# A change to a kernel

A Trainium2 kernel in raw Bass. Each change is traced through the code before it is run; then its result is given, and at the end why.

## The inputs

From the reference program:

~~~python
kernel_name = 'mk_xattn_ffn_d1_seqx_r8_850fe9'
~~~

The reference program's inputs, by name, type and shape:

~~~text
x: float32 [32, 64, 128]
ctx_1024: float32 [32, 64, 128]
mask_BxS2_ff1: float32 [32, 64]
L0_xattn_Wq: float32 [8, 128, 128]
L0_xattn_Wk: float32 [8, 128, 128]
L0_xattn_Wv: float32 [8, 128, 128]
L0_xattn_Wo: float32 [1024, 128]
L0_xattn_W1: float32 [128, 256]
L0_xattn_b1: float32 [256]
L0_xattn_W2: float32 [256, 128]
L0_xattn_b2: float32 [128]
L0_xattn_gamma: float32 [2]
L0_xattn_beta: float32 [2]
L0_ffn_router_w: float32 [16, 128]
L0_ffn_bias: float32 [16]
L0_ffn_gate_w: float32 [16, 128, 128]
L0_ffn_up_w: float32 [16, 128, 128]
L0_ffn_down_w: float32 [16, 128, 128]
L0_ffn_sh_gate_w: float32 [128, 256]
L0_ffn_sh_up_w: float32 [128, 256]
L0_ffn_sh_down_w: float32 [256, 128]
~~~

## The kernel

This version passes the check below. Parts that the changes do not touch are left out, as marked.

~~~python
from contextlib import ExitStack
import concourse.bass as bass
import concourse.mybir as mybir
import numpy as np
F32 = mybir.dt.float32
F32R = mybir.dt.float32r
ALU = mybir.AluOpType
ACT = mybir.ActivationFunctionType
AX = mybir.AxisListType
P = 128
NB, SEQ = 32, 64
T = NB * SEQ
NT = T // P
CH = 4
TPC = NT // CH
CW = T // CH
# ... lines 17 to 30 left out
LAG = 4
STEPS = 2 * CH
FEW = 2 * STEPS
def build(nc, x, ctx_in, mask, wq, wk, wv, wo, w1, b1, w2, b2, gamma, beta,
          router_w, bias, gate_w, up_w, down_w, sh_gate, sh_up, sh_down, out):
    es = ExitStack()
    with es:
# ... lines 38 to 40 left out
        def sem(name):
            return es.enter_context(nc.semaphore(name))
        x_all = sb("x_all", [P, NT, P])
        ctx_all = sb("ctx_all", [P, NT, P])
        mask_row = sb("mask_row", [P, T])
        mask_add = sb("mask_add", [P, CW])
# ... lines 47 to 63 left out
        xnT_hi, xnT_lo = sb("xnT_hi", [P, CW], F32R), sb("xnT_lo", [P, CW], F32R)
        cT_hi, cT_lo = sb("cT_hi", [P, CW], F32R), sb("cT_lo", [P, CW], F32R)
        cT_m = sb("cT_m", [P, CW + SEQ])
# ... lines 67 to 75 left out
        x1_T = sb("x1_T", [P, CW])
        hid = sb("hid", [P, NF, CW])
        z = x1_b2
        xm_T = sb("xm_T", [P, CW])
        y = x2 = ctx_all
        x_beta = x_all
        mT_hi, mT_lo = sb("mT_hi", [P, T], F32R), sb("mT_lo", [P, T], F32R)
        logits = sb("logits", [P, NT, NE])
# ... lines 84 to 95 left out
        comb = [wqk_in[:].rearrange("p a h k -> p (a h k)"), wvo_in[:].rearrange("p a h k -> p (a h k)")]
        wT_flat = wT[:].rearrange("p a h k -> p (a h k)").rearrange("p (n t) -> p n t", t=CW)
        silu, s_u, act = ([wT_flat[:, 2 * a + i, :] for i in range(2)] for a in range(3))
        act_hi = [w[:].rearrange("p h k -> p (h k)")[:, i * CW:(i + 1) * CW] for w in (qk_hi, qk_lo) for i in range(2)]
        act_lo = [w[:, i * CW:(i + 1) * CW] for w in (vo_hi, vo_lo) for i in range(2)]
        comb_dram = nc.dram_tensor("comb_dram", [2, P, P], F32, kind="Internal").ap()
        BATCH = [(0, NT // 2), (NT // 2, NT // 2)]
        lower = sb("lower", [P, NG, NG])
        top8 = sb("top8", [P, NT, 8])
        w_sum = sb("w_sum", [P, NT])
        w_inv = sb("w_inv", [P, NT])
        comb_w = sb("comb_w", [P, NT, NE])
        comb_T = sb("comb_T", [P, len(BATCH), P])
        q_flat = q_T[:].rearrange("p b h s -> p (b h s)")
        class Scratch:
            def __init__(self, b):
                self.n = n = BATCH[b][1]
                room, at = ((comb[0], 0), (q_flat, 0))[b]
# ... lines 114 to 123 left out
        bank = [es.enter_context(nc.psum_tensor(f"bank{i}", [P, CW], F32)) for i in range(8)]
# ... lines 125 to 138 left out
        wT_done = [sem(f"wT_done{i}") for i in range(3)]
        fold_done = sem("fold_done")
        fold_hi, fold_lo = sem("fold_hi"), sem("fold_lo")
        stat_ready = [sem(f"stat_ready{i}") for i in range(4)]
        mean_var_ready = [sem(f"mean_var_ready{i}") for i in range(4)]
        var_ready = [sem(f"var_ready{i}") for i in range(4)]
        rstd_step = [sem(f"rstd_step{i}") for i in range(4)]
        rstd_ready = [sem(f"rstd_ready{i}") for i in range(4)]
        norm_ready = [sem(f"norm_ready{i}") for i in range(4)]
# ... lines 148 to 157 stand in the diff
        xm_full, mT_lo_ready = sem("xm_full"), sem("mT_lo_ready")
        logits_full, logits_ready = sem("logits_full"), sem("logits_ready")
        x1_b2_ready, x_beta_ready = sem("x1_b2_ready"), sem("x_beta_ready")
        mT_hi_ready, xm_T_ready = sem("mT_hi_ready"), sem("xm_T_ready")
        sigmoid_ready, route_step, route_done = sem("sigmoid_ready"), sem("route_step"), sem("route_done")
# ... lines 163 to 169 stand in the diff
        acc_copied = [sem(f"acc_copied{i}") for i in range(CH)]
        out_turned, out_ready, stored = sem("out_turned"), sem("out_ready"), sem("stored")
        fold_bank = [bank[6], bank[7], bank[3], bank[4]]
        USES = 2 + NH + 2 * TPC
        per_slot = USES // 3
        assert USES % 3 == 0
        QUERY, VALUE = 2, 2 + NH
        def nth_use(c, k):
# ... lines 178 to 183 stand in the diff
            return isinstance(j, int) and j == 0
        def weighted(n):
            return not (isinstance(n, int) and n < FEW and FIRST[n][0] < NSH)
        def weighed_count(n):
            return n + 1 - (sum(not weighted(m) for m in range(n + 1)) if isinstance(n, int) else NSH * CH)
        POSTS = 4
        def post_count(c, k):
            return c * POSTS + k
        xm_bank = [work[2] if c == CH - 2 else post_bank for c in range(CH)]
# ... lines 193 to 198 left out
        def _(sp):
# ... lines 200 to 224 left out
            for b, (t0, tn) in enumerate(BATCH):
                sp.wait_ge(comb_T_ready, b + 1)
                sp.dma_start(rows[t0 * NE:(t0 + tn) * NE], comb_T[0:tn * NE, b, :]).then_inc(comb_stored, 16)
                sp.wait_ge(comb_stored, 16 * (b + 1))
                for i in range(b, 2):
                    sp.dma_start(comb[i][:, t0 * P:(t0 + tn) * P].rearrange("p (t n) -> p t n", n=P),
                                 to_all(i, t0, tn)).then_inc(comb_loaded[i], 16)
            def load_combine(j, i, used):
                sp.wait_ge(weighed_ready, used)
                sp.dma_start(comb[i].rearrange("p (t n) -> p t n", n=P),
                             to_all(j * 2 + (i - NSH), 0, NT)).then_inc(comb_loaded[i], 16)
            for i in range(2):
                load_combine(2, i, weighed_count(FIRST.index((2 + i, CH - 1))))
# ... lines 238 to 240 left out
            for c in range(CH):
                sp.wait_ge(out_ready, c + 1)
                sp.dma_start(out_t[:, c * TPC:(c + 1) * TPC, :],
                             x2[:, c * TPC:(c + 1) * TPC, :]).then_inc(stored, 16)
            sp.wait_ge(stored, 16 * CH)
        @block.gpsimd
        def _(pool):
            def inverse_root(n, c):
                pool.wait_ge(var_ready[n], c + 1)
                if n in (1, 2):
                    pool.tensor_tensor(rstd[n][:], var_eps[n][:], neg_half[:], ALU.pow).then_inc(rstd_step[n], 1)
                    pool.wait_ge(rstd_step[n], c + 1)
                    pool.tensor_scalar(rstd_g[n][:], rstd[n][:], gam[:, n - 1:n], None,
                                       ALU.mult).then_inc(rstd_ready[n], 1)
                else:
                    pool.tensor_tensor(rstd[n][:], var_eps[n][:], neg_half[:], ALU.pow).then_inc(rstd_ready[n], 1)
            def subtract_max(c, p):
                i = (c * TPC + p) % SRING
                pool.wait_ge(max_ready, c * TPC + (p + 1))
                pool.tensor_tensor(sc_m[i][:], sc_m[i][:],
                                   nmax[i][:].rearrange("p (b h) -> p b h", h=HP).unsqueeze(3)
                                   .to_broadcast([P, 2, HP, SEQ]), ALU.add).then_inc(sub_ready, 1)
            def normalise_probs(c, p):
                i = (c * TPC + p) % SRING
                pool.wait_ge(rsum_ready, c * TPC + (p + 1))
                if not (c == 0 and p < 2):
                    pool.wait_ge(t_full, c * TPC + (p - 1))
                pool.tensor_tensor(prob[p % 2][:].rearrange("p h b t -> p b h t"), sc_m[i][:],
                                   rsum[i][:].rearrange("p (b h) -> p b h", h=HP).unsqueeze(3)
                                   .to_broadcast([P, 2, HP, SEQ]), ALU.mult).then_inc(prob_ready, 1)
            def add_b2(c):
                pool.wait_ge(norm_ready[1], c + 1)
                if c:
                    pool.wait_ge(norm_ready[2], c)
                pool.tensor_tensor(x1_b2[:], x1[:], b2_beta[:].unsqueeze(1).to_broadcast([P, TPC, P]),
                                   ALU.add).then_inc(x1_b2_ready, 1)
# ... lines 277 to 286 left out
            inverse_root(0, 0)
            pool.memset(small_T[:], 0.0).then_inc(small_zero, 1)
            pool.memset(cT_m[:, CW:], 0.0)
# ... lines 290 to 299 left out
            def split_lo(part, e, slot):
                a, b = (0, 2 * P) if part == "gu" else (2 * P, 3 * P)
                hi, lo = (gu_hi_ready, gu_lo_ready) if part == "gu" else (dn_hi_ready, dn_lo_ready)
                pool.wait_ge(hi, e + 1)
                pool.tensor_tensor(we_lo[slot][:, a:b], w_exp[:, bass.ds(e, 1), a:b].rearrange("p e n -> p (e n)"),
                                   we_hi[slot][:, a:b].bitcast(F32), ALU.subtract).then_inc(lo, 1)
            for c in range(CH + 1):
# ... lines 307 to 309 left out
                if before:
                    inverse_root(2, c - 2)
                if last and now:
                    add_beta(c - 1)
                if before and now:
                    for part in ("gu", "dn"):
                        split_lo(part, c - 2, c - 2)
                if c == CH:
                    for part in ("gu", "dn"):
                        split_lo(part, 2, 2)
                    add_beta(CH - 1)
                if before and now:
                    inverse_root(3, c - 2)
                if now:
                    subtract_max(c, 0)
                if last:
                    inverse_root(1, c - 1)
# ... lines 327 to 330 left out
                if last:
                    add_b2(c - 1)
                if c + 1 < CH:
                    inverse_root(0, c + 1)
# ... lines 335 to 338 left out
            def weigh(j, k):
                n = j * STEPS + k
                i, c = (FIRST if early(j) else LATER)[k]
                pool.wait_ge(s_u_ready, n + 1)
                pool.wait_ge(act_lo_ready, n - 1)
                if early(j):
                    i -= NSH
                    if c == 0:
                        pool.wait_ge(comb_loaded[i], 16)
                    elif c >= CH // 2 and i == 0:
                        pool.wait_ge(first_ready, c - CH // 2 + 1)
                    elif c == CH // 2:
                        pool.wait_ge(comb_loaded[i], 32)
                elif c == 0:
                    pool.wait_ge(comb_loaded[i], (j + i) * 16)
                pool.tensor_tensor(act[k % 2], s_u[k % 2], comb[i][:, c * CW:(c + 1) * CW], ALU.mult).then_inc(weighed_ready, 1)
            def experts(j, last):
                for k in range(STEPS):
                    if k == 0:
                        split_lo("gu", j * 2 + 1, 1)
                    if k == 3:
                        split_lo("dn", j * 2, 0)
                    if k == 4 and not last:
# ... lines 362 to 368 stand in the diff
                    pool.wait_ge(act_lo_ready, k)
                pool.wait_ge(act_hi_ready, k + 1)
                pool.tensor_tensor(act_lo[k % 4], act[k % 2], act_hi[k % 4].bitcast(F32),
                                   ALU.subtract).then_inc(act_lo_ready, 1)
            def mT_low(c):
                pool.wait_ge(mT_hi_ready, c + 1)
                pool.tensor_tensor(mT_lo[:, bass.ts(c, CW)], xm_T[:], mT_hi[:, bass.ts(c, CW)].bitcast(F32),
# ... lines 376 to 397 stand in the diff
        @block.scalar
        def _(a):
            a.dma_start(wqk_in[:, 0], wq.rearrange("h d k -> d h k")).then_inc(ld_wq, 16)
            a.dma_start(wqk_in[:, 1], wk.rearrange("h d k -> d h k")).then_inc(ld_wk, 16)
            def xnT_high(c):
                a.wait_ge(work_full[0], nth_use(c, 0))
                if c:
                    a.wait_ge(work_full[(VALUE - 1) % 3], nth_use(c - 1, VALUE - 1))
                a.copy(xnT_hi[:], work[0][:]).then_inc(xnT_hi_ready, 1)
            def cT_high(c):
# ... lines 408 to 410 left out
                a.copy(cT_hi[:], work[1][:]).then_inc(cT_hi_ready, 1)
# ... lines 412 to 426 left out
            def exponent(c, p):
                a.wait_ge(sub_ready, c * TPC + (p + 1))
                i = (c * TPC + p) % SRING
                a.activation(sc_m[i][:], sc_m[i][:], ACT.Exp).then_inc(exp_ready, 1)
# ... lines 431 to 439 left out
            def turn_x1(c):
                a.wait_ge(post_full, c * POSTS + 1)
                a.activation(x1_T[:], post_bank[:], ACT.Identity, bias=bet[:, 0:1]).then_inc(post_free, 1)
            def hidden(c, j):
                a.wait_ge(post_full, c * POSTS + (2 + j))
                a.activation(hid[:, j, :], post_bank[:], ACT.Relu,
                             bias=small_T[:, NE + j:NE + j + 1]).then_inc(post_free, 1)
            def xm_high(c):
                a.wait_ge(xm_full, c + 1)
                if c:
                    a.wait_ge(mT_lo_ready, c)
                    a.wait_ge(logits_full, c)
                a.copy(xm_T[:], xm_bank[c][:]).then_inc(xm_T_ready, 1)
                a.wait_ge(xm_T_ready, c + 1)
                a.copy(mT_hi[:, bass.ts(c, CW)], xm_T[:]).then_inc(mT_hi_ready, 1)
            def fold_high(i):
                a.wait_ge(fold_done, i + 1)
                hi, half = (qk_hi, qk_hi, vo_hi, vo_hi)[i], i % 2
                dst = hi[:, half * HP:(half + 1) * HP, :].rearrange("p h d -> p (h d)") if i < 2 else \
                    hi[:, half * CW:(half + 1) * CW]
                a.copy(dst, fold_bank[i][:]).then_inc(fold_hi, 1)
            def router_sigmoid(b):
                t0, tn = BATCH[b]
                a.wait_ge(logits_ready, (t0 + tn) // TPC)
                if b == 0:
                    a.activation(scratch[b].score, logits[:, t0:t0 + tn, :], ACT.Exp, scale=-1.0).then_inc(sigmoid_ready, 1)
                else:
                    a.activation(scratch[b].score, logits[:, t0:t0 + tn, :], ACT.Sigmoid).then_inc(sigmoid_ready, 1)
            def split_hi(part, e, slot):
                a0, b0 = (0, 2 * P) if part == "gu" else (2 * P, 3 * P)
                hi = gu_hi_ready if part == "gu" else dn_hi_ready
                a.copy(we_hi[slot][:, a0:b0],
                       w_exp[:, bass.ds(e, 1), a0:b0].rearrange("p e n -> p (e n)")).then_inc(hi, 1)
# ... lines 473 to 477 left out
            for c in range(CH + 1):
# ... lines 479 to 495 left out
                if c == CH:
                    for part in ("gu", "dn"):
                        split_hi(part, 3, 3)
# ... lines 499 to 508 left out
                if before:
                    xm_high(c - 2)
# ... lines 511 to 514 left out
                if c == CH - 1:
                    router_sigmoid(0)
                if c == 1:
                    a.wait_ge(ld_vec, 64)
                if last:
                    turn_x1(c - 1)
                spread(c, 0)
                exponent(c, 2)
                if last:
                    hidden(c - 1, 0)
                value(c, 2)
                if last:
                    hidden(c - 1, 1)
# ... lines 528 to 530 left out
                if c:
                    if c == 1:
                        a.wait_ge(ld_exp, 6 * 16)
                    for part in ("gu", "dn"):
                        split_hi(part, c - 1, c - 1)
            def gate(j, k):
                n = j * STEPS + k
                a.wait_ge(h_full, n + 1)
                if not (early(j) and k < 2):
                    a.wait_ge(s_u_ready, n - 1)
                a.activation(silu[k % 2], h_bank[k % 2][:], ACT.Silu).then_inc(silu_ready, 1)
            def act_high(j, k):
                n = j * STEPS + k
                if weighted(n):
                    a.wait_ge(weighed_ready, weighed_count(n))
                else:
                    a.wait_ge(s_u_ready, n + 1)
                if not (early(j) and k < 4):
                    a.wait_ge(down_full, n - 3)
                a.copy(act_hi[k % 4], act[k % 2]).then_inc(act_hi_ready, 1)
            def experts(j, last):
                for k in range(STEPS):
                    if k == 0:
                        a.wait_ge(u_full, j * STEPS)
                        split_hi("gu", j * 2 + 1, 1)
                    if k == 3:
                        a.wait_ge(down_full, j * STEPS - 1)
                        split_hi("dn", j * 2, 0)
                    if k == 4 and not last:
                        a.wait_ge(u_full, j * STEPS + CH)
                        split_hi("gu", j * 2 + 2, 0)
                    if k == 5:
                        a.wait_ge(down_full, j * STEPS)
                        split_hi("dn", j * 2 + 1, 1)
                    gate(j, k)
                    act_high(j, k - 1)
# ... lines 567 to 597 stand in the diff
            act_high(NX // 2, -1)
            for c in range(0, CH, 2):
                a.wait_ge(down_full, NX * CH - CH + c + 1)
                a.copy(q_flat[:, c * CW:(c + 1) * CW], acc[c][:]).then_inc(acc_copied[c], 1)
        @block.vector
        def _(v):
            def statistics(n, c, src):
                for t in range(TPC):
                    last = v.bn_stats(stat[n][:, t, :], src[:, t, :])
                last.then_inc(stat_ready[n], 1)
                v.wait_ge(stat_ready[n], c + 1)
                for t in range(TPC):
                    last = v.bn_aggr(mean_var[n][:, t, :], stat[n][:, t, :])
                last.then_inc(mean_var_ready[n], 1)
                v.wait_ge(mean_var_ready[n], c + 1)
                v.tensor_scalar(var_eps[n][:], mean_var[n][:, :, 1], EPS_ATTN if n in (1, 2) else EPS_IN, None,
                                ALU.add).then_inc(var_ready[n], 1)
            def normalise(n, c, src):
                v.wait_ge(rstd_ready[n], c + 1)
                by = rstd_g if n in (1, 2) else rstd
                for t in range(TPC):
                    last = v.tensor_scalar(cen[n][:, t, :], src[:, t, :], mean_var[n][:, t, 0:1], by[n][:, t:t + 1],
                                           ALU.subtract, ALU.mult)
                last.then_inc(norm_ready[n], 1)
            def tokens(t, c):
                return t[:, c * TPC:(c + 1) * TPC, :]
            def residual(c):
                normalise(2, c, z)
                v.wait_ge(norm_ready[2], c + 1)
                v.wait_ge(x_beta_ready, c + 1)
                v.tensor_tensor(tokens(x2, c), ffn_n[:], tokens(x_beta, c), ALU.add).then_inc(x2_ready, 1)
                v.wait_ge(x2_ready, c + 1)
            def xnT_low(c):
                v.wait_ge(xnT_hi_ready, c + 1)
                v.tensor_tensor(xnT_lo[:], work[0][:], xnT_hi[:].bitcast(F32), ALU.subtract).then_inc(work_free[0], 1)
            def cT_low(c):
                v.wait_ge(cT_hi_ready, c + 1)
                v.tensor_tensor(cT_lo[:], work[1][:], cT_hi[:].bitcast(F32), ALU.subtract).then_inc(cT_lo_ready, 1)
                if c:
                    v.wait_ge(sc_full, c * TPC)
                v.tensor_tensor(cT_m[:, 0:CW], work[1][:], mask_row[:, bass.ts(c, CW)],
                                ALU.mult).then_inc(work_free[1], 1)
                v.tensor_scalar(mask_add[:], mask_row[:, bass.ts(c, CW)], -1.0, BIG, ALU.add,
                                ALU.mult).then_inc(mask_done, 1)
# ... lines 642 to 661 left out
            def sum_of_exp(c, p):
                i = (c * TPC + p) % SRING
                v.wait_ge(exp_ready, c * TPC + (p + 1))
                v.tensor_reduce(esum[i][:].rearrange("p (b h) -> p b h", h=HP), sc_m[i][:], AX.X,
                                ALU.add).then_inc(sum_ready, 1)
                v.wait_ge(sum_ready, c * TPC + (p + 1))
                v.reciprocal(rsum[i][:], esum[i][:]).then_inc(rsum_ready, 1)
            def add_ctx(c, p):
                v.wait_ge(av_full, c * TPC + (p + 1))
                tile = y[:, bass.ds(c * TPC + p, 1), :].rearrange("p o d -> p (o d)")
                v.tensor_tensor(tile, av_bank[:, 0:P], tile, ALU.add).then_inc(y_ready, 1)
            def add_ffn(c):
                v.wait_ge(post_full, c * POSTS + 4)
                v.wait_ge(x1_b2_ready, c + 1)
                v.tensor_tensor(z[:], post_bank[:].rearrange("p (t d) -> p t d", d=P), x1_b2[:],
                                ALU.add).then_inc(post_free, 1)
                v.wait_ge(post_free, post_count(c, 4))
            def mT_low(c):
                v.wait_ge(mT_hi_ready, c + 1)
                v.tensor_tensor(mT_lo[:, bass.ts(c, CW)], xm_T[:], mT_hi[:, bass.ts(c, CW)].bitcast(F32),
                                ALU.subtract).then_inc(mT_lo_ready, 1)
            def take_logits(c):
                v.wait_ge(logits_full, c + 1)
                v.tensor_copy(logits[:, bass.ts(c, TPC), :],
                              xm_bank[c][:].rearrange("p (t n) -> p t n", n=P)[:, :, 0:NE]).then_inc(logits_ready, 1)
            def fold_low(i):
                v.wait_ge(fold_hi, i + 1)
                half = i % 2
                dst, src = (w[:, half * HP:(half + 1) * HP, :].rearrange("p h d -> p (h d)") if i < 2 else
                            w[:, half * CW:(half + 1) * CW] for w in ((qk_lo, qk_hi) if i < 2 else (vo_lo, vo_hi)))
                v.tensor_tensor(dst, fold_bank[i][:], src.bitcast(F32), ALU.subtract).then_inc(fold_lo, 1)
            v.wait_ge(ld_x0, 16)
            statistics(0, 0, tokens(x_all, 0))
# ... lines 695 to 699 left out
            normalise(0, 0, tokens(x_all, 0))
# ... lines 701 to 712 left out
            def bias_scores(b):
                r = scratch[b]
                v.wait_ge(sigmoid_ready, b + 1)
                if b == 0:
                    done(v.tensor_scalar(r.m_tmp, r.score, 1.0, None, ALU.add))
                    done(v.reciprocal(r.score, r.m_tmp))
                v.memset(r.choice[:, :, NE:], MARK)
                done(v.tensor_tensor(r.biased, r.score, bias_row[:].unsqueeze(1).to_broadcast([P, r.n, NE]), ALU.add))
            def group_scores(b):
                r = scratch[b]
                s4 = r.biased.rearrange("p t (g n) -> p t g n", n=EPG)
                v.tensor_tensor(r.pair_sum[:, :, :, 0:3], s4[:, :, :, 0:3], s4[:, :, :, 1:4], ALU.add)
                v.tensor_tensor(r.pair_sum[:, :, :, 3:5], s4[:, :, :, 0:2], s4[:, :, :, 2:4], ALU.add)
                done(v.tensor_tensor(r.pair_sum[:, :, :, 5:6], s4[:, :, :, 0:1], s4[:, :, :, 3:4], ALU.add))
                done(v.tensor_reduce(r.g_score, r.pair_sum, AX.X, ALU.max))
            def keep_groups(b):
# ... lines 729 to 736 left out
                done(v.tensor_tensor(r.gg_b, r.gg_b, before, ALU.mult))
# ... lines 738 to 741 left out
                v.tensor_scalar(r.g_less, r.g_rank, 1.5, -1.0, ALU.is_gt, ALU.mult)
                done(v.scalar_tensor_tensor(r.m_tmp.rearrange("p t (g n) -> p t g n", n=EPG), drop, 1.5,
                                            r.biased.rearrange("p t (g n) -> p t g n", n=EPG), ALU.is_lt, ALU.mult))
                done(v.tensor_tensor(r.choice[:, :, 0:NE].rearrange("p t (g n) -> p t g n", n=EPG),
                                     r.m_tmp.rearrange("p t (g n) -> p t g n", n=EPG), less, ALU.add))
            def keep_experts(b):
                r = scratch[b]
                t0, tn = BATCH[b]
                for t in range(tn):
                    last = v.max(top8[:, t0 + t, :], r.choice[:, t, 0:NE])
                done(last)
                done(v.memset(top8[:, t0:t0 + tn, TOPK:], MARK))
                for t in range(tn):
                    last = v.match_replace(r.taken[:, t, :], top8[:, t0 + t, :], r.choice[:, t, :], TAKEN)
                done(last)
            def combine(b):
# ... lines 758 to 760 left out
                done(v.scalar_tensor_tensor(r.kept_score, r.taken[:, :, 0:NE], TAKEN, r.score,
                                            ALU.is_equal, ALU.mult))
# ... lines 763 to 765 left out
                v.scalar_tensor_tensor(comb_w[:, t0:t0 + tn, :], r.kept_score, ROUTE_SCALE, by_token(w_inv, b, NE),
                                       ALU.mult, ALU.mult).then_inc(route_done, 1)
            def take_combine(b):
                rows = BATCH[b][1] * NE
                v.wait_ge(comb_turned, b + 1)
                v.tensor_copy(comb_T[0:rows, b, :], comb_bank[b][0:rows, 0:P]).then_inc(comb_T_ready, 1)
            for c in range(CH + 1):
# ... lines 773 to 775 left out
                if before:
                    add_ffn(c - 2)
# ... lines 778 to 780 left out
                if before:
                    statistics(2, c - 2, z)
# ... lines 783 to 787 left out
                if c == CH:
                    combine(0)
                    residual(c - 2)
                    add_ctx(c - 1, 3)
                    v.wait_ge(y_ready, c * TPC)
                    statistics(1, c - 1, tokens(y, c - 1))
                    break
                if before:
                    residual(c - 2)
                if before:
                    statistics(3, c - 2, tokens(x2, c - 2))
                if before:
                    normalise(3, c - 2, tokens(x2, c - 2))
# ... lines 801 to 803 left out
                if last:
                    v.wait_ge(y_ready, c * TPC)
                    statistics(1, c - 1, tokens(y, c - 1))
                if before:
                    mT_low(c - 2)
                mask_and_max(c, 1)
                if before:
                    take_logits(c - 2)
                if last:
                    normalise(1, c - 1, tokens(y, c - 1))
# ... lines 814 to 817 left out
                if c + 1 < CH:
                    statistics(0, c + 1, tokens(x_all, c + 1))
                else:
                    bias_scores(0)
                    group_scores(0)
                mask_and_max(c, 2)
                sum_of_exp(c, 1)
                if c + 1 < CH:
                    normalise(0, c + 1, tokens(x_all, c + 1))
# ... lines 827 to 829 left out
                if c + 1 == CH:
                    keep_groups(0)
                add_ctx(c, 1)
                if c + 1 == CH:
                    keep_experts(0)
            def gate_up(j, k):
                n = j * STEPS + k
                v.wait_ge(silu_ready, n + 1)
                v.wait_ge(u_full, n + 1)
                if not weighted(n):
                    if k >= 2:
                        v.wait_ge(act_lo_ready, n - 1)
                    v.tensor_tensor(act[k % 2], u_bank[k % 2][:], silu[k % 2], ALU.mult).then_inc(s_u_ready, 1)
                    return
                if weighted(n - 2):
                    v.wait_ge(weighed_ready, weighed_count(n - 2))
                v.tensor_tensor(s_u[k % 2], u_bank[k % 2][:], silu[k % 2], ALU.mult).then_inc(s_u_ready, 1)
            def act_low(j, k):
                n = j * STEPS + k
                if early(j) and k - 1 in POOL_LOW:
                    v.wait_ge(act_lo_ready, k)
                v.wait_ge(act_hi_ready, n + 1)
                v.tensor_tensor(act_lo[k % 4], act[k % 2], act_hi[k % 4].bitcast(F32),
                                ALU.subtract).then_inc(act_lo_ready, 1)
            def weigh(j, k):
                n = j * STEPS + k
                i, c = LATER[k]
                v.wait_ge(s_u_ready, n + 1)
# ... lines 858 to 907 stand in the diff
                v.wait_ge(down_full, NX * CH - CH + c + 1)
                v.tensor_copy(q_flat[:, c * CW:(c + 1) * CW], acc[c][:]).then_inc(acc_copied[c], 1)
            for c in range(CH):
                v.wait_ge(out_turned, c + 1)
                v.tensor_tensor(x2[:, c * TPC:(c + 1) * TPC, :], (h_bank + u_bank)[c][:].rearrange("p (t d) -> p t d", d=P),
                                x2[:, c * TPC:(c + 1) * TPC, :], ALU.add).then_inc(out_ready, 1)
        @block.tensor
        def _(pe):
            def three(dst, w_hi, w_lo, m_hi, m_lo, start, stop):
# ... lines 917 to 945 left out
            def values(c, p):
                if p == 0:
                    pe.wait_ge(cT_lo_ready, c + 1)
                tok = slice(p * P, (p + 1) * P)
                for j in range(2):
                    k = VALUE + 2 * p + j
                    w = work_bank(c, k)
                    cols = slice(j * CW, (j + 1) * CW)
# ... lines 954 to 979 left out
            def attend(c, p):
# ... lines 981 to 984 left out
                if not (c == 0 and p == 0):
                    pe.wait_ge(y_ready, c * TPC + p)
# ... lines 987 to 992 left out
            def turn_x1(c):
                pe.wait_ge(norm_ready[1], c + 1)
                if 0 < c < CH - 1:
                    pe.wait_ge(logits_ready, c)
                if c == CH - 1:
                    post_bank_for(c, 0)
                for t in range(TPC):
                    last = pe.transpose(post_bank[:, t * P:(t + 1) * P], x1[:, t, :], ident[:])
                last.then_inc(post_full, 1)
            def ffn_up(c, j):
                post_bank_for(c, 1 + j)
                pe.matmul(post_bank[:], w1_in[:, j * P:(j + 1) * P], x1_T[:],
                          start=True, stop=True).then_inc(post_full, 1)
            def ffn_down(c):
                post_bank_for(c, 3)
                for t in range(TPC):
                    for j in range(NF):
                        last = pe.matmul(post_bank[:, t * P:(t + 1) * P], hid[:, j, t * P:(t + 1) * P],
                                         w2_in[:, j, :], start=(j == 0), stop=(j == NF - 1))
                last.then_inc(post_full, 1)
            def turn_xm(c):
                if c == CH - 2:
                    pe.wait_ge(work_free[2], nth_use(CH - 1, USES - 1))
                    pe.wait_ge(comb_T_ready, 1)
                else:
                    post_bank_for(c, POSTS)
                pe.wait_ge(norm_ready[3], c + 1)
                for t in range(TPC):
                    last = pe.transpose(xm_bank[c][:, t * P:(t + 1) * P], xm[:, t, :], ident[:])
                last.then_inc(xm_full, 1)
            def route(c):
                pe.wait_ge(xm_T_ready, c + 1)
                for t in range(TPC):
# ... lines 1026 to 1031 stand in the diff
                for half in range(2):
                    for h in range(HP):
                        src = wqk_in[:, i, half * HP + h, :] if i < 2 else wv_in[:, half * HP + h, :]
                        last = pe.transpose(bank[2 * i + half][:, h * P:(h + 1) * P], src, ident[:])
                    last.then_inc(w_turned, 1)
            for i in range(2):
                pe.wait_ge(wT_done[i], 2)
            for half in range(2):
                for h in range(HP):
                    hh = half * HP + h
# ... lines 1042 to 1055 left out
            for c in range(CH + 1):
# ... lines 1057 to 1060 left out
                if last:
                    attend(c - 1, 2)
# ... lines 1063 to 1076 left out
                if last and now:
                    attend(c - 1, 3)
# ... lines 1079 to 1085 left out
                if before:
                    turn_xm(c - 2)
                scores(c, 1)
                if before:
                    route(c - 2)
                values(c, 1)
                scores(c, 2)
                if last:
                    turn_x1(c - 1)
                values(c, 2)
                turn_probs(c, 0)
                if last:
                    ffn_up(c - 1, 0)
                scores(c, 3)
                attend(c, 0)
                if last:
                    ffn_up(c - 1, 1)
                turn_probs(c, 1)
                values(c, 3)
                attend(c, 1)
                turn_probs(c, 2)
                if last:
                    ffn_down(c - 1)
            def turn_combine(b):
                t0, tn = BATCH[b]
                pe.wait_ge(route_done, b + 1)
                if b == 0:
                    pe.wait_ge(work_free[2], nth_use(CH - 1, USES - 1))
                else:
                    pe.wait_ge(logits_ready, CH)
                pe.transpose(comb_bank[b][0:tn * NE, 0:P], comb_w[:, t0:t0 + tn, :].rearrange("p t e -> p (t e)"),
                             ident[:]).then_inc(comb_turned, 1)
            def first_weights(c):
                for t in range(TPC):
                    row = (c * TPC + t - BATCH[1][0]) * NE
                    last = pe.matmul(post_bank[:, t * P:(t + 1) * P], ident[:, row:row + 1].to_broadcast([P, P]),
                                     comb_T[:, 1, :], start=True, stop=True)
                last.then_inc(first_full, 1)
            def up(j, k):
                n = j * STEPS + k
                i, c = (FIRST if early(j) else LATER)[k]
                if c == 0:
                    pe.wait_ge(gu_lo_ready, j * 2 + (i + 1))
                if early(j) and i == 0:
                    pe.wait_ge(mT_lo_ready, c + 1)
                cols = slice(c * CW, (c + 1) * CW)
# ... lines 1132 to 1137 left out
                three(u_bank[k % 2][:], we_hi[i][:, P:2 * P], we_lo[i][:, P:2 * P], mT_hi[:, cols], mT_lo[:, cols],
                      True, True).then_inc(u_full, 1)
            def down(j, k, stop=False):
                n = j * STEPS + k
                if isinstance(j, int) and n < FEW:
                    i, c = FIRST[n]
                    pe.wait_ge(dn_lo_ready, i + 1)
                else:
                    i, c = LATER[k]
                    if c == 0:
                        pe.wait_ge(dn_lo_ready, j * 2 + (i + 1) - (2 if k < 0 else 0))
                pe.wait_ge(act_lo_ready, n + 1)
# ... lines 1150 to 1191 stand in the diff
            with pe.Fori(3, NX // 2) as j:
                for k in range(STEPS):
                    up(j, k)
                    down(j, k - LAG)
            for k in range(-LAG, 0):
                down(NX // 2, k, stop=True)
            for c in range(CH):
                pe.wait_ge(acc_copied[c], 1)
                pe.wait_ge(s_u_ready, NX * CH)
                dst = (h_bank + u_bank)[c]
                for t in range(TPC):
                    last = pe.transpose(dst[:, t * P:(t + 1) * P], q_flat[:, c * CW + t * P:c * CW + (t + 1) * P], ident[:])
# ... lines 1204 to 1221 left out
~~~

## The check

Each version is built for the chip and then run in the instruction-level simulator with its race detector on. The run must end, and the outputs must be finite and agree with the reference within bounds. A version can fail by a data race, a semaphore race, a deadlock, NaN or inf, wrong values, a read of memory that it has not written, or a refusal by the build. The simulator fills memory that was never written with NaN and refuses most reads of bytes that still belong to an earlier tile.

## Change 1, to the kernel above

~~~diff
--- before.py
+++ after.py
@@ -148,10 +148,11 @@
         b2_beta_ready, x2_ready = sem("b2_beta_ready"), sem("x2_ready")
         work_full = [sem(f"work_full{i}") for i in range(3)]
         work_free = [sem(f"work_free{i}") for i in range(3)]
-        xnT_hi_ready, xnT_ready = sem("xnT_hi_ready"), sem("xnT_ready")
-        cT_hi_ready, cT_lo_ready, cT_m_ready = sem("cT_hi_ready"), sem("cT_lo_ready"), sem("cT_m_ready")
+        xnT_hi_ready = sem("xnT_hi_ready")
+        cT_hi_ready, cT_lo_ready = sem("cT_hi_ready"), sem("cT_lo_ready")
         sc_full, sc_taken, max_ready = sem("sc_full"), sem("sc_taken"), sem("max_ready")
-        sub_ready, exp_ready, sum_ready, rsum_ready = sem("sub_ready"), sem("exp_ready"), sem("sum_ready"), sem("rsum_ready")
+        sub_ready, exp_ready = sem("sub_ready"), sem("exp_ready")
+        sum_ready, rsum_ready = sem("sum_ready"), sem("rsum_ready")
         prob_ready, t_full, prob_T_ready = sem("prob_ready"), sem("t_full"), sem("prob_T_ready")
         av_full, y_ready = sem("av_full"), sem("y_ready")
         post_full, post_free = sem("post_full"), sem("post_free")
@@ -163,7 +164,8 @@
         comb_turned, comb_T_ready, comb_stored = sem("comb_turned"), sem("comb_T_ready"), sem("comb_stored")
         first_full, first_ready = sem("first_full"), sem("first_ready")
         comb_loaded = [sem(f"comb_loaded{i}") for i in range(2)]
-        gu_hi_ready, gu_lo_ready, dn_hi_ready, dn_lo_ready = sem("gu_hi_ready"), sem("gu_lo_ready"), sem("dn_hi_ready"), sem("dn_lo_ready")
+        gu_hi_ready, gu_lo_ready = sem("gu_hi_ready"), sem("gu_lo_ready")
+        dn_hi_ready, dn_lo_ready = sem("dn_hi_ready"), sem("dn_lo_ready")
         h_full, u_full, down_full = sem("h_full"), sem("u_full"), sem("down_full")
         silu_ready, s_u_ready, weighed_ready = sem("silu_ready"), sem("s_u_ready"), sem("weighed_ready")
         act_hi_ready, act_lo_ready = sem("act_hi_ready"), sem("act_lo_ready")
@@ -178,6 +180,7 @@
             return c * per_slot + (k // 3 + 1)
         FIRST = [(0, 0), (0, 1), (1, 0), (1, 1), (2, 0), (2, 1), (3, 0), (3, 1),
                  (0, 2), (1, 2), (0, 3), (1, 3), (2, 2), (2, 3), (3, 2), (3, 3)]
+        DVE_WEIGHS = (3, 5, 7)
         POOL_LOW = (0, 1, 2, 3, 8, 9, 10, 11)
         LATER = [(i, c) for i in range(2) for c in range(CH)]
         def early(j):
@@ -362,7 +365,7 @@
                         split_lo("gu", j * 2 + 2, 0)
                     if k == 5:
                         split_lo("dn", j * 2 + 1, 1)
-                    if k % 2 == 0:
+                    if k not in DVE_WEIGHS:
                         weigh(j, k)
             def act_low(k):
                 if k:
@@ -376,22 +379,26 @@
                                    ALU.subtract).then_inc(mT_lo_ready, 1)
             for part in ("gu", "dn"):
                 split_lo(part, 3, 3)
-            for k in range(FEW):
-                if k == 1:
-                    inverse_root(3, CH - 2)
-                if k == 2:
-                    add_b2(CH - 1)
-                if weighted(k):
-                    weigh(0, k)
-                if k in POOL_LOW:
-                    act_low(k)
-                if k == 4:
-                    inverse_root(2, CH - 1)
-                if k == 5:
-                    mT_low(CH - 2)
-                    inverse_root(3, CH - 1)
-                if k == 13:
-                    split_lo("gu", 4, 0)
+            act_low(0)
+            inverse_root(3, CH - 2)
+            act_low(1)
+            add_b2(CH - 1)
+            act_low(2)
+            act_low(3)
+            weigh(0, 4)
+            inverse_root(2, CH - 1)
+            weigh(0, 5)
+            mT_low(CH - 2)
+            inverse_root(3, CH - 1)
+            weigh(0, 6)
+            weigh(0, 7)
+            for k in range(8, 12):
+                act_low(k)
+            weigh(0, 12)
+            weigh(0, 13)
+            split_lo("gu", 4, 0)
+            weigh(0, 14)
+            weigh(0, 15)
             with pool.Fori(2, NX // 2 - 1) as j:
                 experts(j, False)
             experts(NX // 2 - 1, True)
@@ -567,31 +574,42 @@
             def first_weights(c):
                 a.wait_ge(first_full, c - CH // 2 + 1)
                 a.copy(comb[0][:, c * CW:(c + 1) * CW], post_bank[:]).then_inc(first_ready, 1)
-            for k in range(FEW):
-                if k == 8:
-                    xm_high(CH - 1)
+            gate(0, 0)
+            gate(0, 1)
+            act_high(0, 0)
+            gate(0, 2)
+            turn_x1(CH - 1)
+            act_high(0, 1)
+            gate(0, 3)
+            hidden(CH - 1, 0)
+            act_high(0, 2)
+            hidden(CH - 1, 1)
+            gate(0, 4)
+            act_high(0, 3)
+            gate(0, 5)
+            act_high(0, 4)
+            xm_high(CH - 2)
+            gate(0, 6)
+            act_high(0, 5)
+            gate(0, 7)
+            act_high(0, 6)
+            xm_high(CH - 1)
+            gate(0, 8)
+            router_sigmoid(1)
+            act_high(0, 7)
+            for k in range(9, 13):
                 gate(0, k)
-                if k == 2:
-                    turn_x1(CH - 1)
-                if k == 3:
-                    hidden(CH - 1, 0)
-                    act_high(0, 2)
-                    hidden(CH - 1, 1)
-                if k == 8:
-                    router_sigmoid(1)
-                if k in (13, 14):
-                    first_weights(CH // 2 + k - 13)
-                if 1 <= k <= 12 and k != 3:
-                    act_high(0, k - 1)
-                if k == 5:
-                    xm_high(CH - 2)
-                if k == 14:
-                    act_high(0, 12)
-                    a.wait_ge(u_full, FIRST.index((0, CH - 1)) + 1)
-                    split_hi("gu", 4, 0)
-                if k == 15:
-                    act_high(0, 13)
-                    act_high(0, 14)
+                act_high(0, k - 1)
+            gate(0, 13)
+            first_weights(CH // 2)
+            gate(0, 14)
+            first_weights(CH // 2 + 1)
+            act_high(0, 12)
+            a.wait_ge(u_full, FIRST.index((0, CH - 1)) + 1)
+            split_hi("gu", 4, 0)
+            gate(0, 15)
+            act_high(0, 13)
+            act_high(0, 14)
             with a.Fori(2, NX // 2 - 1) as j:
                 experts(j, False)
             experts(NX // 2 - 1, True)
@@ -858,50 +876,52 @@
                 v.tensor_tensor(act[k % 2], s_u[k % 2], comb[i][:, c * CW:(c + 1) * CW],
                                 ALU.mult).then_inc(weighed_ready, 1)
             last = CH - 1
-            for k in range(FEW):
-                gate_up(0, k)
-                if k == 0:
-                    take_combine(0)
-                    normalise(1, last, tokens(y, last))
-                if k == 1:
-                    statistics(3, last - 1, tokens(x2, last - 1))
-                if k == 2:
-                    normalise(3, last - 1, tokens(x2, last - 1))
-                if k == 4:
-                    add_ffn(last)
-                    statistics(2, last, z)
-                if k == 5:
-                    act_low(0, 4)
-                    residual(last)
-                    statistics(3, last, tokens(x2, last))
-                if k == 6:
-                    normalise(3, last, tokens(x2, last))
-                    take_logits(last - 1)
-                    act_low(0, 5)
-                if k == 7:
-                    act_low(0, 6)
-                if k == 8:
-                    take_logits(last)
-                    mT_low(last)
-                    bias_scores(1)
-                    group_scores(1)
-                    act_low(0, 7)
-                if k == 9:
-                    keep_groups(1)
-                if k == 10:
-                    keep_experts(1)
-                if k == 11:
-                    combine(1)
-                    take_combine(1)
-                if k >= 14:
-                    act_low(0, k - 2)
-                if k == 15:
-                    act_low(0, 14)
+            gate_up(0, 0)
+            take_combine(0)
+            normalise(1, last, tokens(y, last))
+            gate_up(0, 1)
+            statistics(3, last - 1, tokens(x2, last - 1))
+            gate_up(0, 2)
+            normalise(3, last - 1, tokens(x2, last - 1))
+            gate_up(0, 3)
+            gate_up(0, 4)
+            add_ffn(last)
+            statistics(2, last, z)
+            gate_up(0, 5)
+            act_low(0, 4)
+            residual(last)
+            statistics(3, last, tokens(x2, last))
+            gate_up(0, 6)
+            normalise(3, last, tokens(x2, last))
+            take_logits(last - 1)
+            act_low(0, 5)
+            gate_up(0, 7)
+            act_low(0, 6)
+            gate_up(0, 8)
+            take_logits(last)
+            mT_low(last)
+            bias_scores(1)
+            group_scores(1)
+            act_low(0, 7)
+            gate_up(0, 9)
+            keep_groups(1)
+            gate_up(0, 10)
+            keep_experts(1)
+            gate_up(0, 11)
+            combine(1)
+            take_combine(1)
+            gate_up(0, 12)
+            gate_up(0, 13)
+            gate_up(0, 14)
+            act_low(0, 12)
+            gate_up(0, 15)
+            act_low(0, 13)
+            act_low(0, 14)
             with v.Fori(2, NX // 2) as j:
                 for k in range(STEPS):
                     gate_up(j, k)
                     act_low(j, k - 1)
-                    if k % 2:
+                    if k in DVE_WEIGHS:
                         weigh(j, k)
             act_low(NX // 2, -1)
             for c in range(1, CH, 2):
@@ -1026,6 +1046,7 @@
                     last = pe.matmul(xm_bank[c][:, t * P:(t + 1) * P], xm_T[:, t * P:(t + 1) * P], small_T[:],
                                      start=True, stop=True)
                 last.then_inc(logits_full, 1)
+            last = CH - 1
             pe.wait_ge(ident_done, 1)
             for i, ready in enumerate((ld_wq, ld_wk, ld_wv)):
                 pe.wait_ge(ready, 16)
@@ -1150,42 +1171,49 @@
                 start = isinstance(j, int) and n < FEW and i == 0
                 three(acc[c][:], we_hi[i][:, 2 * P:], we_lo[i][:, 2 * P:], act_hi[k % 4], act_lo[k % 4],
                       start, stop).then_inc(down_full, 1)
-            for k in range(FEW):
+            up(0, 0)
+            attend(last, TPC - 1)
+            turn_combine(0)
+            pe.wait_ge(y_ready, NT)
+            up(0, 1)
+            up(0, 2)
+            turn_x1(last)
+            up(0, 3)
+            ffn_up(last, 0)
+            ffn_up(last, 1)
+            up(0, 4)
+            ffn_down(last)
+            down(0, 0)
+            up(0, 5)
+            down(0, 1)
+            turn_xm(last - 1)
+            up(0, 6)
+            down(0, 2)
+            route(last - 1)
+            up(0, 7)
+            down(0, 3)
+            up(0, 8)
+            turn_xm(last)
+            down(0, 4)
+            route(last)
+            for k in range(9, 12):
                 up(0, k)
-                if k == 0:
-                    attend(CH - 1, TPC - 1)
-                    turn_combine(0)
-                    pe.wait_ge(y_ready, NT)
-                if k == 2:
-                    turn_x1(CH - 1)
-                if k == 3:
-                    ffn_up(CH - 1, 0)
-                    ffn_up(CH - 1, 1)
-                if k == 4:
-                    ffn_down(CH - 1)
-                if k == 8:
-                    turn_xm(CH - 1)
-                if k == 12:
-                    pe.wait_ge(logits_ready, CH - 1)
-                if LAG <= k < 14:
-                    down(0, k - LAG)
-                if k == 5:
-                    turn_xm(CH - 2)
-                if k == 6:
-                    route(CH - 2)
-                if k == 8:
-                    route(CH - 1)
-                if k == 13:
-                    turn_combine(1)
-                    pe.wait_ge(comb_T_ready, 2)
-                    first_weights(CH // 2)
-                if k == 14:
-                    pe.wait_ge(first_ready, 1)
-                    first_weights(CH // 2 + 1)
-                if k == 15:
-                    pe.wait_ge(first_ready, 2)
-                    down(0, 10)
-                    down(0, 11)
+                down(0, k - LAG)
+            up(0, 12)
+            pe.wait_ge(logits_ready, last)
+            down(0, 8)
+            up(0, 13)
+            down(0, 9)
+            turn_combine(1)
+            pe.wait_ge(comb_T_ready, 2)
+            first_weights(CH // 2)
+            up(0, 14)
+            pe.wait_ge(first_ready, 1)
+            first_weights(CH // 2 + 1)
+            up(0, 15)
+            pe.wait_ge(first_ready, 2)
+            down(0, 10)
+            down(0, 11)
             for k in range(STEPS):
                 up(2, k)
                 down(2, k - LAG)
~~~

### Trace

1. Hunks in order.
   - Semaphore declarations: two regrouped, and `xnT_ready`, `cT_m_ready` dropped. The gu/dn group is split over two lines.
   - `DVE_WEIGHS = (3, 5, 7)` is added.
   - Pool `experts`: `k % 2 == 0` becomes `k not in DVE_WEIGHS`. Touches `act`, `s_u`, `comb`, `weighed_ready`.
   - Pool's, Scalar's and Vector's `for k in range(FEW)` loops are written out.
   - Vector's steady loop: `if k % 2` becomes `if k in DVE_WEIGHS`.
   - PE: `last = CH - 1` is added before `pe.wait_ge(ident_done, 1)`.
   - PE's first loop is written out, with `last` for `CH - 1`. Touches `av_bank`, `post_bank`, `xm_bank`, `post_full`, `xm_full`, `logits_full`.

2. Dropped semaphores: does any line still use `xnT_ready` or `cT_m_ready`? None of the printed lines does; the left-out ones cannot be checked.

3. The move of k = 1 to Pool. Pool now weighs k = 0, 1, 2, 4, 6 and Vector 3, 5, 7: eight in all, each once. Is the order of `weighed_ready` increments still fixed?
   - Pool 0, 1, 2 run in the order of one queue, each with its own `pool.wait_ge(s_u_ready, n + 1)`.
   - Vector's k = 3 (j = 2, n = 19) follows `act_low(j, 2)`, which waits `act_hi_ready` 19. That count needs `act_high` of n = 18, which waits `weighed_count(18)` = 11. So Pool's k = 2 has completed.
   - Pool's k = 4 waits `s_u_ready` 21. `gate_up(j, 4)` stands after `weigh(j, 3)` in Vector's strict FIFO queue.
   - The pairs 5/6 and 7/next 0 follow the same two patterns.

4. Buffers for Pool's k = 1, n = 17. It writes `act[1]`, last read by n = 15. `pool.wait_ge(act_lo_ready, n - 1)` asks for 16, so act_low of 15 is done, and that came after act_high of 15. `s_u[1]` is next overwritten by `gate_up(j, 3)`, which waits `weighed_count(n - 2)` with n = 19, i.e. 10: Pool's k = 1. `comb[0]` chunk 1 was covered by Pool's earlier `comb_loaded` wait at c = 0. All operands are SBUF, legal for Pool.

5. Could the move block? Pool's k = 1 needs `gate_up(j, 1)`, which needs `weighed_count(15)`, and `act_low(j, -1)`. Neither needs a later Pool instruction. Pool's k = 3 `split_lo` comes after weigh(2), as it did. No cycle.

6. Pool written out. `weighted` holds for FIRST entries with expert 2 or 3: k = 4 to 7 and 12 to 15. Old order: act_low 0; inverse_root, act_low 1; add_b2, act_low 2; act_low 3; weigh 4, inverse_root(2); weigh 5, mT_low, inverse_root(3); 6; 7; act_low 8 to 11; 12; 13, split_lo; 14; 15. The new list is identical.

7. Scalar written out. Old k = 3: gate, hidden 0, act_high 2, hidden 1; k = 5: gate, act_high 4, xm_high; k = 8: xm_high before gate 8, then sigmoid, act_high 7; k = 13: gate, first_weights with no act_high; k = 14: gate, first_weights, act_high 12, split. All as in the new list.

8. Vector written out. k = 5: gate_up, act_low 4, residual, statistics; k = 6: normalise, take_logits, act_low 5; k = 8 and 14, 15 match too. Here `last = CH - 1` stands immediately before the list, and nested functions keep their own `last`. Its value is 3 at every use.

9. PE written out. Taken with `last` = 3, the order matches: down(0, 1) before turn_xm(2), turn_xm(3) before down(0, 4), route(3) after it, and the `logits_ready` wait before down(0, 8). Is `last` still 3 there?
   - The assignment precedes `pe.wait_ge(ident_done, 1)`. A few lines on, in the same function body, stands `last = pe.transpose(bank[2 * i + half]...` followed by `last.then_inc(w_turned, 1)`. That rebinds the same local name.
   - Then `for c in range(CH + 1):` tests `if last:`, `if last and now:`. With `attend(c - 1, 2)` under it, `last` must be false at c = 0, so the left-out head of the loop (1057 to 1060) must set it again.
   - At c = 4 `if last: attend(c - 1, 2)` must still run, since only `attend(last, TPC - 1)` remains for chunk 3 afterwards. So it ends as a true flag, most plausibly `True`, equal to 1.
   - After the loop come only `def`s, whose own `last` is local, then `up(0, 0)` and `attend(last, TPC - 1)`. No printed line restores 3.

10. Follow it with `last` = 1.
    - `attend(1, 3)` waits `pe.wait_ge(y_ready, c * TPC + p)` = 7 instead of 15. `y_ready` passed 7 long ago. The preceding `attend(3, 2)` wrote `av_bank`, and Vector reads it in `add_ctx(3, 2)` after `av_full` 15. The new matmuls write `av_bank` with no wait for that read: a TensorE write against a VectorE read of one bank. The PSUM page says hardware does not arbitrate this. The remaining waits in `attend` are left out; those indexed by c would also be satisfied early.
    - `turn_x1(1)` waits `norm_ready[1]` 2 instead of 4. The later `pe.wait_ge(y_ready, NT)` covers the context sum only, so the transposes read `x1` while `normalise(1, 3)` may still write it.
    - `ffn_up(1, 0)` asks `post_bank_for` for chunk 1's count, already met, so it may overwrite `post_bank` before Scalar's `turn_x1(3)` has read it, and read `x1_T` before it is written.

11. Other outcomes. Does it hang instead? Each call still makes the same number of increments on `av_full`, `post_full`, `xm_full` and `logits_full`, and its waits ask for less, so no cycle appears. Values would also be wrong: `turn_xm(0)` writes `post_bank` while Scalar's `xm_high(CH - 2)` reads `work[2]`. If the flag were some other object, arithmetic could fail at build, but a boolean works as an integer.

12. Weighing. The Pool/Vector rebalancing closes. The misplaced `last = CH - 1` in the PE block does not: PE's tail runs with chunk 1's wait counts. The first fault should be unordered accesses, on `av_bank`, then `x1` and `post_bank`; wrong values would follow only if the race were not reported. Forecast: a data race.

Verdict before the run: it fails with a data race (chance of passing: 3 in 100).

### Result

The version failed with a data race.

~~~text
PsumBankConflict: PSUM bank conflict (core 0): DVE READ(bank6) and the earlier PE WRITE(bank6) both use PSUM bank 6, partitions 0-31, and nothing orders them: the earlier instruction is PE instruction #647 and engine DVE is only synchronized with PE instructions through #631.
Prior Instruction I-2849 :  PE Matmult out=[dt.float32@bank6_set:[[512, 128], [1, 128]]] in=[dt.float32@v_o1_set+640:[[1024, 128], [1, 128]], dt.float32@prob_T1_set+640:[[1024, 128], [1, 128]]] start_tensor_calc=False stop_tensor_calc=False tile_size=(128, 128) tile_position=(0, 0) 
Current Instruction I-1613 : DVE TensorTensor wait:S[av_full]>=15 out=[dt.float32@ctx_all_set+1792:[[2048, 128], [1, 128]]] in=[dt.float32@bank6_set:[[512, 128], [1, 128]], dt.float32@ctx_all_set+1792:[[2048, 128], [1, 128]]] op=AluOpType.add  update:S[y_ready]++1
~~~

## Trying a fix

Steps 9 and 10 found this fault. PE matmul #647 writes bank6 for `attend(last, TPC - 1)` with the rebound `last`, while `add_ctx(3, 2)` reads it after `av_full` 15, synchronized only through #631. The repair sets `last` to 3 after PE's chunk loop.

~~~diff
--- before.py
+++ after.py
@@ -1047,5 +1047,4 @@
                                      start=True, stop=True)
                 last.then_inc(logits_full, 1)
-            last = CH - 1
             pe.wait_ge(ident_done, 1)
             for i, ready in enumerate((ld_wq, ld_wk, ld_wv)):
@@ -1172,4 +1171,5 @@
                 three(acc[c][:], we_hi[i][:, 2 * P:], we_lo[i][:, 2 * P:], act_hi[k % 4], act_lo[k % 4],
                       start, stop).then_inc(down_full, 1)
+            last = CH - 1
             up(0, 0)
             attend(last, TPC - 1)
~~~

With `last` bound to 3 directly before `up(0, 0)`, every call in PE's written-out list has the chunk index of the old loop, and `attend` again waits `y_ready` 15. The helpers that assign `last` keep it local. No count or buffer changes. The remaining risk is a second fault in the move of k = 1 to Pool, which the first race would have hidden; its waits close in the trace, so a pass is expected. Chance of passing: 95 in 100.

The patched version passed the check.

The run confirms that setting `last` directly before `up(0, 0)` removes the reported conflict and that none hid behind it; it was not run on a chip. The patch cures the fault: PE waits with the old loop's counts again, and no wait is added. It gives up nothing of the change. The move of k = 1 to Pool and the dropped semaphores passed only together with the rest. That bank6 is `av_bank` follows from the message, whose DVE instruction is the add of `add_ctx(3, 2)`. That the matmul belongs to `attend` is inferred from its operands, as the body of `attend` is left out.

## Why change 1 failed

A Python local holds what the last executed assignment gave it, and PE's block uses `last` as scratch for a transpose and then as the chunk loop's flag. The flag's value after the loop, likely `True`, rests on a left-out line. That `last` no longer held 3 is borne out by the patch, which only moves the assignment and passed. Before the change the literal `CH - 1` protected these calls.

The fault is one that a chip could meet: the Trainium skill's PSUM page says that a TensorE write at the same time as a VectorE read of one bank and quadrant is not arbitrated, raises an error and mostly gives the reader wrong data.

The trace in hindsight. Steps 9 and 10 decided it, and both hold on the missing order at `av_bank`. Step 11's "its waits ask for less" is inexact: with 1, `turn_x1` takes its other branch and asks for `logits_ready` 1, which PE's earlier `turn_x1(1)` had already awaited, so nothing blocks there. `turn_xm(0)` likewise takes its other branch, which PE's earlier `turn_xm(0)` had already passed.

Step 9's value 1 rests on the left-out loop head; the message shows the missing order, not the number. Step 10's `post_bank` and `x1_T` remarks rest on the left-out `post_bank_for`. Those and the `x1` race were never reported by a run.

Steps 3 to 5 agree with the run: the patched version keeps the move of k = 1 to Pool and passed. It also keeps the dropped semaphores, so no left-out line that the build executes needed them, which step 2 had left open.

To carry over. When a literal index is replaced by a local name in a long kernel function, look for every rebinding of that name between the assignment and the use, and recompute the wait counts with the value it really holds.
